# A change to a kernel

A Trainium2 kernel in raw Bass. Each change is traced through the code before it is run; then its result is given, and at the end why.

## The inputs

From the reference program:

~~~python
kernel_name = 'mk_conv_attn_hybrid_d4_conv_nhwc256_r4_5ef033'
~~~

The reference program's inputs, by name, type and shape:

~~~text
x: float32 [2, 16, 16, 64]
L0_conv_W_lk: float32 [64, 64]
L0_conv_W_rk: float32 [64, 64]
L0_conv_W_lv: float32 [64, 64]
L0_conv_W_rv: float32 [64, 64]
L0_conv_W_out: float32 [64, 64]
L0_conv_ln_agg_g: float32 [64]
L0_conv_ln_agg_b: float32 [64]
L0_conv_W1: float32 [64, 128]
L0_conv_b1: float32 [128]
L0_conv_W2: float32 [128, 64]
L0_conv_b2: float32 [64]
L0_conv_ln2_g: float32 [64]
L0_conv_ln2_b: float32 [64]
L1_conv_Wq: float32 [64, 64]
L1_conv_q_bias: float32 [64]
L1_conv_Wk: float32 [64, 64]
L1_conv_Wv: float32 [64, 64]
L1_conv_v_bias: float32 [64]
L1_conv_Wo: float32 [64, 64]
L1_conv_bo: float32 [64]
L2_attn_Wq: float32 [64, 512]
L2_attn_Wk: float32 [64, 512]
L2_attn_Wv: float32 [64, 512]
L2_attn_Wu: float32 [512, 64]
L2_attn_bu: float32 [64]
L2_ffn_Wr: float32 [64, 8]
L2_ffn_br: float32 [8]
L2_ffn_ln_g: float32 [8, 64]
L2_ffn_ln_b: float32 [8, 64]
L2_ffn_W1: float32 [8, 64, 256]
L2_ffn_b1: float32 [8, 256]
L2_ffn_W2: float32 [8, 256, 64]
L2_ffn_b2: float32 [8, 64]
L3_attn_norm_w: float32 [6, 64]
L3_attn_in_proj_w: float32 [6, 64, 256]
L3_attn_conv_w: float32 [6, 128, 4]
L3_attn_conv_b: float32 [6, 128]
L3_attn_x_proj_w: float32 [6, 128, 48]
L3_attn_dt_proj_w: float32 [6, 16, 128]
L3_attn_dt_proj_b: float32 [6, 128]
L3_attn_A_log: float32 [6, 128, 16]
L3_attn_D: float32 [6, 128]
L3_attn_out_proj_w: float32 [6, 128, 64]
L3_attn_norm_f_w: float32 [64]
L3_ffn_Wr: float32 [64, 8]
L3_ffn_br: float32 [8]
L3_ffn_W1: float32 [8, 64, 128]
L3_ffn_b1: float32 [8, 128]
L3_ffn_W2: float32 [8, 128, 64]
L3_ffn_b2: float32 [8, 64]
L3_ffn_gamma: float32 [64]
L3_ffn_beta: float32 [64]
~~~

## The kernel

This version passes the check below. Parts that the changes do not touch are left out, as marked.

~~~python
from contextlib import ExitStack
import numpy as np
import concourse.bass as bass
from concourse import mybir
F32 = mybir.dt.float32
BF16 = mybir.dt.bfloat16
ALU = mybir.AluOpType
ACT = mybir.ActivationFunctionType
AX = mybir.AxisListType
P = 128
B, GRID, D = 2, 16, 64
N = GRID * GRID
HALF = N // P
NG = HALF * B
H8 = 8
NE = 8
HID2 = 256
NL, DI, DS, RANK = 6, 128, 16, 16
SG = 4
NSG = DS // SG
UNITS = NL * B
# ... lines 22 to 26 left out
        kind=np.polynomial.Polynomial).coef)
# ... lines 28 to 35 left out
        self.at, self.size = {}, 0
# ... lines 37 to 39 left out
    def of(self, tensor, name, rows=P):
        a, n = self.at[name]
        return tensor[0:rows, a:a + n]
CONST = Columns([("ident", P), ("heads", P), ("pairs", P), ("rope", 4 * N),
                 ("fold", D), ("experts", 4 * P), ("before", NE * NE), ("pick", 32)])
W0 = Columns([("lk", P), ("lv", P), ("rk", P), ("rv", P), ("out", P), ("w1", P), ("w2", D), ("b1", 1)])
W1 = Columns([("q", P), ("qs", P), ("k", P), ("ks", P), ("v", P), ("o", 2 * D), ("qb", 1), ("qsb", 1)])
W2 = Columns([("q", 512), ("k", 512), ("v", 512), ("u", 4 * D)])
W3 = Columns([("wr", NE), ("w1", NE * HID2), ("w2", 2 * NE * D), ("b1", 2 * NE), ("g", NE), ("b", NE), ("b2", D)])
W5 = Columns([("wr", B * NE), ("w1", NE * P), ("w2", NE * D), ("b1", NE), ("b2", D)])
WM = Columns([("inu", P), ("cw", 2 * P), ("inz", P), ("xp", 112), ("dtw", P), ("out", D),
              ("alog", DS), ("cb", 1), ("dtb", 1), ("d", 1), ("norm", 1)])
ROWS = Columns([(n, D) for n in ("agg_g", "agg_b", "b2", "ln2_g", "ln2_b", "vb", "bo", "bu", "normf",
                                 "gamma", "beta")] + [("br2", NE), ("br3", NE)])
def hybrid(nc, x, const, w0, w1, w2, w3, w5, wm, rows, out):
    ctx = ExitStack()
# ... lines 56 to 61 stand in the diff
                sems[name] = ctx.enter_context(nc.semaphore(name))
            return sems[name]
        cst = sb("cst", [P, CONST.size])
        w0t, w1t, w2t = sb("w0t", [P, W0.size]), sb("w1t", [P, W1.size]), sb("w2t", [P, W2.size])
        w3t, w5t = sb("w3t", [P, W3.size]), sb("w5t", [P, W5.size])
        wmt = [sb(f"wmt{k}", [P, WM.size]) for k in range(2)]
        rowt = sb("rowt", [P, ROWS.size])
        X = sb("X", [P, HALF, B, D])
        Y = sb("Y", [P, HALF, B, D])
# ... lines 71 to 77 stand in the diff
        lnv = sb("lnv", [P, 9, NG])
        rstd = sb("rstd", [P, 9, NG])
# ... lines 80 to 82 left out
        pick_b = sb("pick_b", [P, 32], BF16)
        PS = ctx.enter_context(nc.psum_tensor("PS", [P, 8, 512], F32))
        ident = CONST.of(cst, "ident")
# ... lines 86 to 103 left out
        mlp_hid = big[:, 1280:1792].rearrange("p (b n) -> p b n", b=B)
# ... lines 105 to 114 left out
        qz = big[:, 20480:24576].rearrange("p (c j b n) -> p c j b n", c=4, j=2, b=B)
        kT = big[:, 10240:12288].rearrange("p (c b n) -> p c b n", c=4, b=B)
        v2 = big[:, 12288:14336].rearrange("p (a b e) -> p a b e", a=2, b=B)
        oT = big[:, 14336:16384].rearrange("p (c b n) -> p c b n", c=4, b=B)
        hid = big[:, 0:8192].rearrange("p (e b n) -> p e b n", e=16, b=B)
        w1g = big[:, 8192:10240]
        yT = big[:, 10496:12544].rearrange("p (e n) -> p e n", e=4)
        wT = big[0:NE, 12544:13056]
# ... lines 123 to 136 stand in the diff
        uc, gz, dt, dtu, yg = (two(n, [P, N]) for n in ("uc", "gz", "dt", "dtu", "yg"))
        sp_u, sp_m = two("sp_u", [P, N]), two("sp_m", [P, N])
        ht = two("ht", [P, N + 4])
        hs2 = two("hs2", [P, HALF, P])
        xds, stack = two("xds", [P, N]), two("stack", [P, N], BF16)
        rest = sb("rest", [96, N])
        wcv, alog, amat = two("wcv", [P, 2 * P]), two("alog", [P, DS]), two("amat", [P, DS])
        dmat = two("dmat", [P, P])
        ssq, msq, rms = two("ssq", [P, 2]), two("msq", [P, 2]), two("rms", [P, 2])
        hbias = two("hbias", [P, 1])
# ... lines 147 to 158 stand in the diff
        @block.sync
        def _(sp):
# ... lines 161 to 168 left out
            sp.dma_start(w1t[:], w1).then_inc(sem("ld_w1"), 16)
            sp.dma_start(w2t[:], w2).then_inc(sem("ld_w2"), 16)
            sp.dma_start(w3t[:], w3).then_inc(sem("ld_w3"), 16)
# ... lines 172 to 181 stand in the diff
                sp.dma_start(oview[:, a], Z[:, a]).then_inc(sem("stored"), 16)
            sp.wait_ge(sem("stored"), 16 * HALF)
        @block.tensor
        def _(pe):
            def to_T2(src, dst, ready, count, done):
                pe.wait_ge(sem(ready), count)
# ... lines 188 to 193 stand in the diff
            pe.wait_ge(sem("e_xTs"), 1)
            for t, name in enumerate(("lk", "rk", "lv", "rv")):
# ... lines 196 to 200 left out
                pe.wait_ge(sem("e_lkrk"), c + 1)
# ... lines 202 to 219 left out
            for a in range(HALF):
                last = pe.matmul(PS[:, 1, a * P:(a + 1) * P], edge_num[:, a * P:(a + 1) * P], W0.of(w0t, "out"),
# ... lines 222 to 230 stand in the diff
                    g = a * B + b
# ... lines 232 to 238 stand in the diff
            pe.wait_ge(sem("g_x"), 1)
# ... lines 240 to 288 left out
            for a in range(HALF):
                for b in range(B):
                    gr = a * B + b
                    for g in range(2):
                        last = pe.matmul(PS[:, 6, gr * D:(gr + 1) * D], opad[:, 2 * b + g, a * P:(a + 1) * P],
# ... lines 294 to 317 stand in the diff
                return last
# ... lines 319 to 326 stand in the diff
                return last
# ... lines 328 to 340 left out
            for a in range(HALF):
                for b in range(B):
                    g = a * B + b
# ... lines 344 to 358 stand in the diff
            last.then_inc(sem("x_wT"), 1)
# ... lines 360 to 365 left out
                        pe.wait_ge(sem("x_gelu"), e + 1)
# ... lines 367 to 371 left out
                    pe.wait_ge(sem("x_gelu"), 2 * NE)
# ... lines 373 to 389 left out
            def prep_in(u, k, b, layers):
# ... lines 391 to 434 stand in the diff
            def out_proj(u, k, b):
                pe.wait_ge(sem("m_gate"), u + 1)
# ... lines 437 to 439 left out
                last.then_inc(sem("m_hid"), 1)
            def pe_step(i, s, first=False, last=False):
                u = i * 4 + s
                k, b = (s // 2) % 2, s % 2
                nk, nb = ((s + 1) // 2) % 2, (s + 1) % 2
# ... lines 445 to 476 stand in the diff
            prep_transpose(0, 0, 0)
# ... lines 478 to 488 left out
            to_T2(Y, PS[:, 0, 0:N], "ln_norm", 7 * NG, "y_T")
            pe.wait_ge(sem("y_mean"), 1)
# ... lines 491 to 504 stand in the diff
                for b in range(B):
                    last = pe.matmul(PS[64 * b:64 * b + 64, 4, 0:N], w2w[:, b, e], hid5[:, e, b],
# ... lines 507 to 516 left out
        def _(v):
            def ln(j, src, dst, gain=None, shift=None):
# ... lines 519 to 527 left out
                if gain is not None:
                    v.wait_ge(sem("ld_rows"), 16)
                    v.wait_ge(sem("ln_norm"), (j + 1) * NG)
# ... lines 531 to 539 stand in the diff
# ... lines 540 to 549 left out
                                r.unsqueeze(2).to_broadcast([P, GRID, 2, GRID]), ALU.mult).then_inc(sem("e_lkrk"), 1)
# ... lines 551 to 576 left out
            v.tensor_tensor(b1e, W3.of(w3t, "b1"), PS[:, 2, 0:16], ALU.add).then_inc(sem("x_b1s"), 1)
            v.wait_ge(sem("e_out"), 1)
# ... lines 579 to 591 stand in the diff
# ... lines 592 to 641 left out
# ... lines 642 to 656 stand in the diff
# ... lines 657 to 661 left out
            v.wait_ge(sem("ln_norm"), 4 * NG)
            ln(4, Yg, Zg)
# ... lines 664 to 670 stand in the diff
            def softmax_shift(dst, src, top, n):
                chain(v.tensor_reduce(top, per(src, n), AX.X, ALU.max))
                chain(v.tensor_tensor(per(dst, n), per(src, n), over(top, n), ALU.subtract))
            def top2(mask, p, n, gt, eq):
                sh = [P, n, NE, NE]
                mine = per(p, n).unsqueeze(3).to_broadcast(sh)
# ... lines 677 to 683 stand in the diff
                chain(v.tensor_reduce(mask, view(gt), AX.X, ALU.add))
# ... lines 685 to 706 left out
            for pair in range(4):
# ... lines 708 to 710 left out
                if pair:
                    v.wait_ge(sem("x_yw"), 2 * pair)
                    v.tensor_tensor(yT[:, 0], yT[:, 0], yT[:, pair], ALU.add).then_inc(sem("x_yw"), 1)
            v.wait_ge(sem("x_out"), 1)
# ... lines 715 to 742 stand in the diff
                v.tensor_tensor(dtu[b][:], dt[b][:], uc[b][:], ALU.mult).then_inc(sem("m_dtu"), 1)
            def v_step(i, s, first=False, last=False):
                u = i * 4 + s
# ... lines 746 to 772 stand in the diff
# ... lines 773 to 788 left out
# ... lines 789 to 795 stand in the diff
# ... lines 796 to 838 left out
            v.wait_ge(sem("ln_out"), 6)
            v.tensor_tensor(Zg, Zg, Xg, ALU.add).then_inc(sem("result"), 1)
        @block.scalar
        def _(act):
# ... lines 843 to 854 left out
            for c in range(8):
                act.wait_ge(sem("e_shift"), c + 1)
                act.activation(strip(expd, c), strip(shifted, c), ACT.Exp, scale=8.0 ** -0.5)\
# ... lines 858 to 864 stand in the diff
            act.activation(small[:, 6:7], small[:, 5:6], ACT.Ln, bias=eps_t[:]).then_inc(sem("g_log"), 1)
# ... lines 866 to 886 left out
# ... lines 887 to 895 stand in the diff
            for c in range(2, 4):
                copy(oT[:, c].rearrange("p b n -> p (b n)"), PS[:, 4 + c]).then_inc(sem("a_oT"), 1)
# ... lines 898 to 900 left out
# ... lines 901 to 908 stand in the diff
                if pair >= 2:
                    act.wait_ge(sem("x_yw"), 2 * pair - 3)
# ... lines 911 to 923 left out
            def prep_ht(u, k, b):
                act.wait_ge(sem("m_tr"), u + 1)
                for c in range(2):
                    rows_ = slice(64 * c, 64 * c + 64)
# ... lines 928 to 940 stand in the diff
                act.wait_ge(sem("m_xds"), u + 1)
                act.activation(stack[b][0:96], xds[b][0:96], ACT.Copy).then_inc(sem("m_hi"), 1)
            def prep_softplus(u, k, b):
# ... lines 944 to 947 left out
                act.activation(sp_u[b][:], sp_u[b][:], ACT.Exp, scale=-1.0).then_inc(sem("m_u"), 1)
                act.wait_ge(sem("m_u"), u + 1)
# ... lines 950 to 960 stand in the diff
                    act.activation(alog[k][:], WM.of(wmt[k], "alog"), ACT.Exp).then_inc(sem("m_alog"), 1)
            def a_step(i, s, first=False, last=False):
                u = i * 4 + s
                k, b = (s // 2) % 2, s % 2
# ... lines 965 to 981 stand in the diff
            prep_norm(0, 0, 0, ("ln_norm", 6 * NG))
# ... lines 983 to 1000 left out
            for n, dst in enumerate((spr, spr, swt)):
# ... lines 1002 to 1009 stand in the diff
        @block.gpsimd
        def _(pool):
            for q, (_, bq, _) in enumerate(quadratics()):
                pool.memset(quad_t[:, q:q + 1], bq).then_inc(sem("consts0"), 1)
# ... lines 1014 to 1022 stand in the diff
                pool.tensor_tensor(strip(lvrv, c).rearrange("p a (x y) -> p a x y", y=GRID),
                                   l.unsqueeze(3).to_broadcast([P, GRID, 2, GRID]),
# ... lines 1025 to 1030 left out
                pool.memset(ht[b][:], 0.0).then_inc(sem("consts0"), 1)
            pool.memset(qz, 0.0).then_inc(sem("consts0"), 1)
# ... lines 1033 to 1040 left out
            for e in range(NE):
                pool.tensor_scalar(w1g[:, e * HID2:(e + 1) * HID2], W3.of(w3t, "w1")[:, e * HID2:(e + 1) * HID2],
# ... lines 1043 to 1049 stand in the diff
                    .then_inc(sem("m_wc"), 1)
            def prep_rates(i, s, k):
                pool.wait_ge(sem("m_alog"), i * 2 + s // 2 + 1)
# ... lines 1053 to 1059 stand in the diff
                    .then_inc(sem("m_msq"), 1)
                pool.wait_ge(sem("m_msq"), u + 1)
                pool.tensor_tensor(rms[b][:], msq[b][:], power_t[:].to_broadcast([P, 2]), ALU.pow)\
                    .then_inc(sem("m_rms"), 1)
                pool.wait_ge(sem("m_rms"), u + 1)
                sh = [P, HALF, 2, D]
                pool.tensor_tensor(hs2[b][:].rearrange("p a (c e) -> p a c e", c=2),
                                   Y[:, :, b].unsqueeze(2).to_broadcast(sh),
# ... lines 1068 to 1075 stand in the diff
                pool.wait_ge(sem("m_xds"), u + 1)
                pool.tensor_tensor(rest[:], xds[b][0:96], stack[b][0:96], ALU.subtract).then_inc(sem("m_split"), 1)
                pool.wait_ge(sem("m_split"), u * 3 + 1)
                pool.tensor_tensor(stack[b][32:64], rest[32:64], zero_t[32:64].to_broadcast([32, N]),
                                   ALU.add).then_inc(sem("m_split"), 1)
                pool.wait_ge(sem("m_split"), u * 3 + 2)
                pool.tensor_tensor(stack[b][64:96], rest[64:96], zero_t[64:96].to_broadcast([32, N]),
                                   ALU.add).then_inc(sem("m_split"), 1)
# ... lines 1084 to 1114 stand in the diff
    r = np.arange(P)
# ... lines 1116 to 1121 left out
    scale = 8.0 ** -0.5
# ... lines 1123 to 1143 left out
    col = lambda a: np.asarray(a).reshape(-1, 1)
# ... lines 1145 to 1153 left out
    w1 = packed(W1, {"q": diagonal(wq), "qs": diagonal(wq[:, swap]), "k": diagonal(wk), "ks": diagonal(wk[:, swap]),
                     "v": diagonal(wv), "o": wo_pad.reshape(P, -1), "qb": twice(col(qb)),
                     "qsb": twice(col(qb[swap]))})
    w2 = packed(W2, {"q": twice(i["L2_attn_Wq"]), "k": twice(i["L2_attn_Wk"]), "v": twice(i["L2_attn_Wv"]),
                     "u": np.asarray(i["L2_attn_Wu"]).reshape(4, P, D).transpose(1, 0, 2).reshape(P, -1)})
    flat = lambda w: np.asarray(w).transpose(1, 0, 2).reshape(np.asarray(w).shape[1], -1)
# ... lines 1160 to 1196 left out
~~~

## The check

Each version is built for the chip and then run in the instruction-level simulator with its race detector on. The run must end, and the outputs must be finite and agree with the reference within bounds. A version can fail by a data race, a semaphore race, a deadlock, NaN or inf, wrong values, a read of memory that it has not written, or a refusal by the build. The simulator fills memory that was never written with NaN and refuses most reads of bytes that still belong to an earlier tile. The race detector takes semaphore waits and drains, with what follows from them, as order. Queue order serves between TensorE's matmuls and transposes, except in the row-tile case below; on another engine it does not order a compute instruction's write after an earlier compute instruction's read, whatever the distance. It also counts as data races, when nothing orders them, two engines on one PSUM bank and 32-partition quadrant, reads included; two matmuls from different row tiles of one tiling mode into one bank and quadrant; and two Pool instructions in which different Q7 cores both read or both write the same 16 partitions, the cores being counted from each operand's start partition. A wait on an engine's compute instruction covers its earlier compute instructions. Most reads of SBUF or PSUM bytes last written under another tensor's name are refused, padding included.

## Change 1, to the kernel above

~~~diff
--- before.py
+++ after.py
@@ -56,6 +56,7 @@
     with ctx:
         def sb(name, shape, dt=F32):
             return ctx.enter_context(nc.sbuf_tensor(name, shape, dt))
+        spill = nc.dram_tensor("spill", (B, DS - SG, N), F32, kind="Internal").ap()
         sems = {}
         def sem(name):
             if name not in sems:
@@ -71,7 +72,6 @@
         Z = sb("Z", [P, HALF, B, D])
         T2a = sb("T2a", [P, N])
         T2b = sb("T2b", [P, N])
-        T2d = sb("T2d", [P, B, N])
         big = sb("big", [P, 6 * 4096])
         stats = sb("stats", [P, 9, NG, 6])
         mv = sb("mv", [P, 9, NG, 2])
@@ -123,14 +123,14 @@
         rt = lambda n, size: big[:, 13312 + n:13312 + n + size]
         hid5 = big[:, 0:4096].rearrange("p (e b n) -> p e b n", e=NE, b=B)
         w2w = big[:, 4096:5120].rearrange("p (b e c) -> p b e c", b=B, e=NE)
-        y_bank = (2, 3, 6, 7, 0, 1, 2, 3)
+        y_bank = (2, 6, 0, 2)
         y_ones, y_b2w = big[0:NE, 5120:5248], small[0:NE, 384:512]
         two = lambda name, shape, dt=F32: [sb(f"{name}{n}", shape, dt) for n in range(2)]
         halves = lambda at, n, inner: [big[:, at + n * t:at + n * (t + 1)].rearrange("p (s n) -> p s n", n=inner)
                                        for t in range(2)]
-        da = halves(0, DS * N, N)
-        dbu = halves(8192, SG * N, N)
-        hst = halves(10240, SG * N, N)
+        bsp = halves(0, (DS - SG) * N, N)
+        dbu = big[:, 8192:12288].rearrange("p (g s n) -> p g s n", g=NSG, s=SG)
+        hst = halves(12288, SG * N, N)
         hc = big[:, 16384:20480].rearrange("p (g s n) -> p g s n", g=NSG, s=SG)
         sp_q = halves(14336, 4 * N, N)
         sg, zs = two("sg", [P, 2, N]), two("zs", [P, N])
@@ -147,12 +147,15 @@
         half_t, power_t = sb("half_t", [P, 1]), sb("power_t", [P, 1])
         sqs = sb("sqs", [P, HALF, D])
         eps_t, zero_t, quad_t = sb("eps_t", [P, 1]), sb("zero_t", [P, 1]), sb("quad_t", [P, 4])
-        yps = [PS[:, 4 + b, 0:N] for b in range(B)]
-        zps = [PS[:, 4 + b, N:2 * N] for b in range(B)]
-        ups = PS[:, 6, 0:N]
-        Bv, Cv = (PS[:, t:t + 2].rearrange("p c (s n) -> p (c s) n", n=N) for t in (0, 2))
-        xd, dtp = PS[0:112, 7, 0:N], PS[:, 7, N:2 * N]
-        hidp, tr = PS[:, 7, 0:P].rearrange("p (a c) -> p a c", a=HALF), PS[:, 7, P:P + N]
+        da = [PS[:, 2 * t:2 * t + 2].rearrange("p c (s n) -> p (c s) n", n=N) for t in range(2)]
+        BCv = PS[:, 4:6].rearrange("p c (s n) -> p (c s) n", n=N)
+        yps = PS[:, 6, 0:N]
+        ups, xd = PS[:, 7, 0:N], PS[0:112, 7, 0:N]
+        tr, zps, dtp = (PS[:, 7, N:2 * N] for _ in range(3))
+        hidp = PS[:, 7, 0:P].rearrange("p (a c) -> p a c", a=HALF)
+        def pair_of(bank, c):
+            at = bank + 2 * (c // 2)
+            return PS[:, at:at + 2, (c % 2) * N:(c % 2 + 1) * N]
         def layer_loaded(eng, i, s):
             eng.wait_ge(sem(f"ld_wm{(s // 2) % 2}"), i * 16 + 16 * (s // 4 + 1))
         block = ctx.enter_context(nc.Block())
@@ -172,10 +175,18 @@
             for k in range(2):
                 sp.dma_start(wmt[k][:], wm[k]).then_inc(sem(f"ld_wm{k}"), 16)
             sp.dma_start(w5t[:], w5).then_inc(sem("ld_w5"), 16)
-            with sp.Fori(0, (NL - 2) // 2) as i:
-                for k in range(2):
-                    sp.wait_ge(sem("m_hid"), i * 4 + 2 * k + 2)
-                    sp.dma_start(wmt[k][:], wm[i * 2 + k + 2]).then_inc(sem(f"ld_wm{k}"), 16)
+            for u in range(UNITS):
+                n, b = u // 2 + 1, u % 2
+                if b == 1 and 2 <= n < NL:
+                    sp.wait_ge(sem("m_hid"), 2 * n - 2)
+                    sp.dma_start(wmt[n % 2][:], wm[n]).then_inc(sem(f"ld_wm{n % 2}"), 16)
+                sp.wait_ge(sem("m_xds"), u + 1)
+                sp.dma_start(spill[b], xds[b][SG:DS, :]).then_inc(sem("st_B"), 16)
+                sp.wait_ge(sem("st_B"), 16 * (u + 1))
+                for g in range(1, NSG):
+                    rows_of = spill[b, SG * (g - 1):SG * g].rearrange("s n -> (s n)")
+                    sp.dma_start(bsp[b][:, SG * (g - 1):SG * g].rearrange("p s n -> p (s n)"),
+                                 rows_of.partition_broadcast(P)).then_inc(sem(f"ld_B{b}{g}"), 16)
             sp.wait_ge(sem("result"), 1)
             oview = out.rearrange("b (a r) c d -> (r c) a b d", a=HALF)
             for a in range(HALF):
@@ -188,6 +199,11 @@
                 for a in range(HALF):
                     last = pe.transpose(dst[:, a * P:(a + 1) * P], half_tm(src, a), ident)
                 last.then_inc(sem(done), 1)
+            def by_batch(dst, weights, src):
+                for b in range(B):
+                    r = slice(64 * b, 64 * b + 64)
+                    last = pe.matmul(dst(b), weights(r), src[r], start=True, stop=True)
+                return last
             pe.wait_ge(sem("ld_x"), 16 * HALF)
             to_T2(X, PS[:, 0, 0:N], "ld_ident", 16, "e_xT")
             pe.wait_ge(sem("ld_w0"), 16)
@@ -222,9 +238,8 @@
                                  start=True, stop=True)
             last.then_inc(sem("e_out"), 1)
             to_T2(Y, PS[:, 2, 0:N], "ln_out", 2, "f0_T")
-            pe.wait_ge(sem("f0_Ts"), B)
-            pe.matmul(PS[:, 3], W0.of(w0t, "w1"), T2d[:].rearrange("p b n -> p (b n)"), start=True, stop=True)\
-                .then_inc(sem("f0_h"), 1)
+            pe.wait_ge(sem("f0_Ts"), 1)
+            by_batch(lambda b: PS[:, 5 + b, 0:N], lambda r: W0.of(w0t, "w1")[r], T2b).then_inc(sem("f0_h"), 1)
             pe.wait_ge(sem("f0_relu"), 1)
             for a in range(HALF):
                 for b in range(B):
@@ -232,7 +247,7 @@
                     last = pe.matmul(PS[:, 4, g * D:(g + 1) * D], mlp_hid[:, b, a * P:(a + 1) * P],
                                      W0.of(w0t, "w2"), start=True, stop=True)
             last.then_inc(sem("f0_y"), 1)
-            to_T2(X, PS[:, 5, 0:N], "ln_out", 4, "g_T")
+            to_T2(X, PS[:, 3, 0:N], "ln_out", 4, "g_T")
             pe.wait_ge(sem("g_stats"), 1)
             pe.matmul(PS[:, 6, 0:2], CONST.of(cst, "pairs"), small[:, 0:2], start=True, stop=True).then_inc(
                 sem("g_pair"), 1)
@@ -294,24 +309,26 @@
                                          wo[:, g], start=(g == 0), stop=(g == 1))
             last.then_inc(sem("r_out"), 1)
             to_T2(Y, PS[:, 7, 0:N], "ln_norm", 3 * NG, "a_T")
-            pe.wait_ge(sem("a_Ts"), B)
+            pe.wait_ge(sem("a_Ts"), 1)
             pe.wait_ge(sem("ld_w2"), 16)
-            both = T2d[:].rearrange("p b n -> p (b n)")
             for t, name in enumerate(("q", "k")):
                 for c in range(4):
-                    if t == 1:
-                        pe.wait_ge(sem("a_q"), 2 * c + 2)
-                    pe.matmul(PS[:, c], W2.of(w2t, name)[:, c * P:(c + 1) * P], both, start=True, stop=True)\
-                        .then_inc(sem("a_proj"), 1)
+                    last = by_batch(lambda b: pair_of(4 * t, c)[:, b],
+                                    lambda r: W2.of(w2t, name)[r, c * P:(c + 1) * P], T2b)
+                    if c % 2:
+                        last.then_inc(sem("a_proj"), 1)
+            pe.wait_ge(sem("a_q"), 8)
             for a in range(HALF):
                 for b in range(B):
-                    pe.matmul(PS[:, 4 + a * B + b], T2d[:, b, a * P:(a + 1) * P], W2.of(w2t, "v"),
+                    r = slice(64 * b, 64 * b + 64)
+                    pe.matmul(PS[:, a * B + b], T2b[r, a * P:(a + 1) * P], W2.of(w2t, "v")[r],
                               start=True, stop=True).then_inc(sem("a_v"), 1)
             def a_scores(i):
                 b, h = divmod(i, H8)
                 c = h // 2
                 if i == 0:
                     pe.wait_ge(sem("a_k"), 4)
+                    pe.wait_ge(sem("a_vs"), NG)
                 for a in range(2):
                     last = pe.matmul(PS[:, i % 2, a * N:(a + 1) * N], qz[:, c, h % 2, b, a * P:(a + 1) * P],
                                      kT[:, c, b], start=True, stop=True)
@@ -319,8 +336,6 @@
             def a_values(i):
                 b, h = divmod(i, H8)
                 c, j = h // 2, 64 * (h % 2)
-                if i == 0:
-                    pe.wait_ge(sem("a_vs"), NG)
                 for m in range(2):
                     last = pe.matmul(PS[j:j + 64, 4 + c, b * N:(b + 1) * N], v2[:, m, b, h * D:(h + 1) * D],
                                      probsT[:, i % 2, m], start=(m == 0), stop=(m == 1))
@@ -344,15 +359,16 @@
                     last = pe.matmul(PS[:, b, 32 + a * NE:32 + (a + 1) * NE], T2a[64 * b:64 * b + 64, a * P:(a + 1) * P],
                                      W3.of(w3t, "wr")[64 * b:64 * b + 64], start=True, stop=True)
             last.then_inc(sem("x_logit"), 1)
-            pe.wait_ge(sem("x_nTs"), B)
+            pe.wait_ge(sem("x_nTs"), 1)
             pe.wait_ge(sem("x_w1g"), NE)
             for e in range(2 * NE):
-                if e >= 4:
-                    pe.wait_ge(sem("x_gelu"), e - 3)
-                pe.matmul(PS[:, 4 + e % 4], w1g[:, e * P:(e + 1) * P], both, start=True, stop=True)\
-                    .then_inc(sem("x_h"), 1)
+                if e >= 4 and e % 2 == 0:
+                    pe.wait_ge(sem("x_gelu"), e - 2)
+                last = by_batch(lambda b: pair_of(4, e % 4)[:, b], lambda r: w1g[r, e * P:(e + 1) * P], T2b)
+                if e % 2:
+                    last.then_inc(sem("x_h"), 1)
             pe.wait_ge(sem("x_w"), 1)
-            pe.wait_ge(sem("x_gelu"), 13)
+            pe.wait_ge(sem("x_gelu"), 14)
             for g in range(NG):
                 a, b = divmod(g, B)
                 last = pe.transpose(PS[0:NE, 4, b * N + a * P:b * N + (a + 1) * P], rt(64 + g * NE, NE), ident)
@@ -391,44 +407,39 @@
                 pe.wait_ge(sem("m_ht"), u * 2 + 2)
                 pe.wait_ge(sem("m_wc"), layers)
                 pe.matmul(ups, wcv[k][:, 0:P], ht[b][:, 3:3 + N], start=True, stop=False)
-                pe.matmul(ups, wcv[k][:, P:2 * P], ht[b][:, 1:1 + N], start=False, stop=True).then_inc(sem("m_up"), 1)
-                pe.matmul(zps[b], WM.of(wmt[k], "inz", 64), ht[b][0:64, 3:3 + N], start=True, stop=True)\
+                pe.matmul(ups, wcv[k][:, P:2 * P], ht[b][:, 1:1 + N], start=False, stop=True)
+                pe.matmul(zps, WM.of(wmt[k], "inz", 64), ht[b][0:64, 3:3 + N], start=True, stop=True)\
                     .then_inc(sem("m_zp"), 1)
             def prep_x(u, k, b):
                 pe.wait_ge(sem("m_uc"), u + 1)
+                pe.wait_ge(sem("m_zs"), u + 1)
                 pe.matmul(xd, WM.of(wmt[k], "xp"), uc[b][:], start=True, stop=True).then_inc(sem("m_xd"), 1)
             def prep_dt(u, k, b):
                 pe.wait_ge(sem("m_xds"), u + 1)
                 pe.matmul(dtp, WM.of(wmt[k], "dtw")[96:112], xds[b][96:112], start=True, stop=True).then_inc(sem("m_dtp"), 1)
-            def spread_b(u, b, g):
-                if g is not None:
-                    if g == 0:
-                        pe.wait_ge(sem("m_stack"), u + 1)
-                    for c in range(SG // 2):
-                        for s in range(2):
-                            last = pe.matmul(PS[:, c, s * N:(s + 1) * N],
-                                             pick_b[0:96, SG * g + 2 * c + s:SG * g + 2 * c + s + 1]
-                                             .to_broadcast([96, P]), stack[b][0:96], start=True, stop=True)
-                    last.then_inc(sem("m_B"), 1)
+            def spread_b(u, b):
+                pe.wait_ge(sem("m_stack"), u + 1)
+                for c in range(SG // 2):
+                    for s in range(2):
+                        col = 2 * c + s
+                        last = pe.matmul(PS[:, 4 + c, s * N:(s + 1) * N],
+                                         pick_b[0:96, col:col + 1].to_broadcast([96, P]), stack[b][0:96],
+                                         start=True, stop=True)
+                last.then_inc(sem("m_B"), 1)
             def spread_c(u, b, g):
                 for c in range(SG // 2):
                     for s in range(2):
                         col = DS + SG * g + 2 * c + s
-                        last = pe.matmul(PS[:, 2 + c, s * N:(s + 1) * N],
+                        last = pe.matmul(PS[:, 4 + c, s * N:(s + 1) * N],
                                          pick_b[0:96, col:col + 1].to_broadcast([96, P]), stack[b][0:96],
                                          start=True, stop=True)
                 last.then_inc(sem("m_C"), 1)
-            def sum_first(u, k, b, half):
-                if half == 0:
-                    pe.wait_ge(sem("m_zs"), u + 1)
-                    pe.matmul(yps[b], dmat[k][:], uc[b][:], start=True, stop=False)
-                    pe.wait_ge(sem("m_pair"), u + 1)
-                for s in range(2 * half, 2 * half + 2):
-                    pe.matmul(yps[b], ident, hc[:, 0, s], start=False, stop=False)
+            def sum_skip(u, k, b):
+                pe.matmul(yps, dmat[k][:], uc[b][:], start=True, stop=False)
             def sum_y(u, b, g):
                 pe.wait_ge(sem("m_hc"), u * NSG + g + 1)
                 for s in range(SG):
-                    last = pe.matmul(yps[b], ident, hc[:, g, s], start=False,
+                    last = pe.matmul(yps, ident, hc[:, g, s], start=False,
                                      stop=(g == NSG - 1 and s == SG - 1))
                 if g == NSG - 1:
                     last.then_inc(sem("m_y"), 1)
@@ -445,32 +456,26 @@
                 pk = ((s - 1) // 2) % 2
                 if not first:
                     sum_y(u + -1, nb, NSG - 1)
-                    pe.wait_ge(sem("m_dbu"), u * NSG)
-                    pe.wait_ge(sem("m_hc"), u * NSG)
-                spread_b(u, b, 0)
-                spread_c(u, b, 0)
+                spread_b(u, b)
                 if not first:
                     out_proj(u + -1, pk, nb)
-                pe.wait_ge(sem("m_dbu"), u * NSG + 1)
-                spread_b(u, b, 1)
+                pe.wait_ge(sem("m_dbu0"), u + 1)
+                spread_c(u, b, 0)
+                sum_skip(u, k, b)
                 if not last:
                     prep_transpose(u + 1, nk, nb)
                 pe.wait_ge(sem("m_hc"), u * NSG + 1)
                 spread_c(u, b, 1)
-                pe.wait_ge(sem("m_dbu"), u * NSG + 2)
-                spread_b(u, b, 2)
                 if not last:
                     prep_in(u + 1, nk, nb, i * 2 + (s + 1) // 2 + 1)
+                sum_y(u, b, 0)
+                if not last:
+                    prep_x(u + 1, nk, nb)
                 pe.wait_ge(sem("m_hc"), u * NSG + 2)
                 spread_c(u, b, 2)
-                pe.wait_ge(sem("m_dbu"), u * NSG + 3)
-                spread_b(u, b, 3)
-                sum_first(u, k, b, 0)
-                if not last:
-                    prep_x(u + 1, nk, nb)
-                sum_first(u, k, b, 1)
                 if not last:
                     prep_dt(u + 1, nk, nb)
+                sum_y(u, b, 1)
                 pe.wait_ge(sem("m_hc"), u * NSG + 3)
                 spread_c(u, b, 3)
                 sum_y(u, b, 2)
@@ -491,14 +496,16 @@
             pe.wait_ge(sem("ld_w5"), 16)
             pe.matmul(PS[:, 1, 0:B * NE], small[:, 16:17].to_broadcast([P, P]), W5.of(w5t, "wr"),
                       start=True, stop=True).then_inc(sem("y_logit"), 1)
-            pe.wait_ge(sem("y_Ts"), B)
+            pe.wait_ge(sem("y_Ts"), 1)
             for e in range(NE):
-                if e == 5:
+                if e == 4:
                     pe.wait_ge(sem("y_shift"), 1)
-                if e >= 6:
-                    pe.wait_ge(sem("y_gelu"), e - 5)
-                pe.matmul(PS[:, y_bank[e]], W5.of(w5t, "w1")[:, e * P:(e + 1) * P], both,
-                          start=True, stop=True).then_inc(sem("y_h"), 1)
+                if e == 6:
+                    pe.wait_ge(sem("y_gelu"), 2)
+                last = by_batch(lambda b: pair_of(y_bank[e // 2], e % 2)[:, b],
+                                lambda r: W5.of(w5t, "w1")[r, e * P:(e + 1) * P], T2a)
+                if e % 2:
+                    last.then_inc(sem("y_h"), 1)
             pe.wait_ge(sem("y_w2w"), 2)
             for e in range(NE):
                 pe.wait_ge(sem("y_gelu"), e + 1)
@@ -531,9 +538,6 @@
                     v.tensor_tensor(dst, dst, row(gain), ALU.mult).then_inc(sem("ln_out"), 1)
                     v.wait_ge(sem("ln_out"), {0: 1, 1: 3, 7: 5}[j])
                     v.tensor_tensor(dst, dst, row(shift), ALU.add).then_inc(sem("ln_out"), 1)
-            def apart(src, done):
-                for b in range(B):
-                    v.tensor_copy(T2d[64 * b:64 * b + 64, b], src[64 * b:64 * b + 64]).then_inc(sem(done), 1)
             steps = [0]
             def chain(ins):
                 steps[0] += 1
@@ -579,13 +583,13 @@
             chain(v.tensor_tensor(Yg, Xg, PS[:, 1, 0:NG * D].rearrange("p (g c) -> p g c", g=NG), ALU.add))
             ln(0, Yg, Yg, "agg_g", "agg_b")
             v.wait_ge(sem("f0_T"), 1)
-            apart(PS[:, 2, 0:N], "f0_Ts")
+            v.tensor_copy(T2b[:], PS[:, 2, 0:N]).then_inc(sem("f0_Ts"), 1)
             chain(v.tensor_tensor(Yg, Yg, row("b2"), ALU.add))
             v.wait_ge(sem("f0_y"), 1)
             chain(v.tensor_tensor(Xg, Yg, PS[:, 4, 0:NG * D].rearrange("p (g c) -> p g c", g=NG), ALU.add))
             ln(1, Xg, Xg, "ln2_g", "ln2_b")
             v.wait_ge(sem("g_T"), 1)
-            xT = PS[:, 5, 0:N]
+            xT = PS[:, 3, 0:N]
             chain(v.bn_stats(stats[:, 8, 0], xT))
             chain(v.bn_aggr(mv[:, 8, 0], stats[:, 8, 0]))
             chain(v.tensor_copy(small[:, 0:1], mv[:, 8, 0, 0:1]))
@@ -642,15 +646,15 @@
             chain(v.tensor_tensor(Xg, Xg, PS[:, 6, 0:NG * D].rearrange("p (g c) -> p g c", g=NG), ALU.add))
             ln(2, Xg, Yg)
             v.wait_ge(sem("a_T"), 1)
-            apart(PS[:, 7, 0:N], "a_Ts")
+            v.tensor_copy(T2b[:], PS[:, 7, 0:N]).then_inc(sem("a_Ts"), 1)
             for c in range(4):
-                v.wait_ge(sem("a_proj"), c + 5)
-                v.tensor_copy(kT[:, c].rearrange("p b n -> p (b n)"), PS[:, c]).then_inc(sem("a_k"), 1)
+                v.wait_ge(sem("a_proj"), c // 2 + 3)
+                v.tensor_copy(kT[:, c], pair_of(4, c)).then_inc(sem("a_k"), 1)
             for a in range(HALF):
                 for b in range(B):
                     g = a * B + b
                     v.wait_ge(sem("a_v"), g + 1)
-                    v.tensor_copy(v2[:, a, b], PS[:, 4 + g]).then_inc(sem("a_vs"), 1)
+                    v.tensor_copy(v2[:, a, b], PS[:, g]).then_inc(sem("a_vs"), 1)
             attention(B * H8)
             v.wait_ge(sem("h_av"), 2 * B * H8)
             for c in range(2):
@@ -664,7 +668,7 @@
             v.wait_ge(sem("x_T"), 1)
             v.tensor_copy(T2a[:], PS[:, 2, 0:N]).then_inc(sem("x_Ts"), 1)
             v.wait_ge(sem("x_nT"), 1)
-            apart(PS[:, 3, 0:N], "x_nTs")
+            v.tensor_copy(T2b[:], PS[:, 3, 0:N]).then_inc(sem("x_nTs"), 1)
             per = lambda ap, n=NG: ap.rearrange("p (g e) -> p g e", g=n)
             def over(ap, n=NG):
                 return ap.unsqueeze(2).to_broadcast([P, n, NE])
@@ -677,7 +681,7 @@
                 other = per(p, n).unsqueeze(2).to_broadcast(sh)
                 view = lambda t: t.rearrange("p (g e j) -> p g e j", g=n, e=NE)
                 before = CONST.of(cst, "before").rearrange("p (e j) -> p e j", e=NE).unsqueeze(1).to_broadcast(sh)
-                v.tensor_tensor(view(gt), other, mine, ALU.is_gt).then_inc(sem("v_gt"), 1)
+                v.tensor_tensor(view(gt), other, mine, ALU.is_gt).then_inc(sem("consts0"), 1)
                 chain(v.tensor_tensor(view(eq), other, mine, ALU.is_equal))
                 chain(v.tensor_tensor(view(eq), view(eq), before, ALU.mult))
                 chain(v.tensor_tensor(gt, gt, eq, ALU.add))
@@ -715,28 +719,30 @@
             chain(v.tensor_tensor(Xg, Xg, PS[:, 7, 0:NG * D].rearrange("p (g c) -> p g c", g=NG), ALU.add))
             ln(5, Xg, Yg)
             v.wait_ge(sem("ln_norm"), 6 * NG)
+            v.memset(PS[:, 0:4].rearrange("p c (s n) -> p (c s) n", n=N)[:, :, 0:1], 0.0).then_inc(sem("consts0"), 1)
             def prep_uc(u, k, b):
                 v.wait_ge(sem("m_sig"), u * 2 + 1)
+                v.wait_ge(sem("m_zs"), u + 1)
                 v.scalar_tensor_tensor(uc[b][:], ups, WM.of(wmt[k], "cb"), sg[b][:, 0], ALU.add, ALU.mult)\
                     .then_inc(sem("m_uc"), 1)
             def gate(u, k, b):
                 v.wait_ge(sem("m_y"), u + 1)
                 v.wait_ge(sem("m_gz"), u + 1)
-                v.tensor_tensor(yg[b][:], yps[b], gz[b][:], ALU.mult).then_inc(sem("m_gate"), 1)
+                v.tensor_tensor(yg[b][:], yps, gz[b][:], ALU.mult).then_inc(sem("m_gate"), 1)
             def residual(u, b):
                 v.wait_ge(sem("m_hid"), u + 1)
                 v.tensor_tensor(Y[:, :, b], Y[:, :, b], hidp, ALU.add).then_inc(sem("m_res"), 1)
             def prep_dt(u, b):
                 for q in range(4):
                     cq = quadratics()[q][2]
-                    v.wait_ge(sem("m_q"), u * 4 + q + 1)
+                    v.wait_ge(sem("m_q"), u * 5 + q + 1)
                     if q > 0:
                         v.wait_ge(sem("m_poly"), u * 4 + q)
                     src = sp_u[b][:] if q == 0 else dt[b][:]
                     v.scalar_tensor_tensor(dt[b][:], sp_q[b][:, q], cq, src, ALU.add, ALU.mult)\
                         .then_inc(sem("m_poly"), 1)
                 v.wait_ge(sem("m_poly"), u * 4 + 4)
-                v.wait_ge(sem("m_relu"), u + 1)
+                v.wait_ge(sem("m_q"), u * 5 + 5)
                 v.tensor_tensor(dt[b][:], dt[b][:], sp_m[b][:], ALU.add).then_inc(sem("m_dt"), 1)
                 v.wait_ge(sem("m_dt"), u + 1)
                 v.wait_ge(sem("m_uc"), u + 1)
@@ -746,27 +752,29 @@
                 k, b = (s // 2) % 2, s % 2
                 nk, nb = ((s + 1) // 2) % 2, (s + 1) % 2
                 pk = ((s - 1) // 2) % 2
+                flat = lambda t: t.rearrange("p s n -> p (s n)")
                 prep_dt(u, b)
                 if not first:
                     gate(u + -1, pk, nb)
+                v.wait_ge(sem("m_B"), u + 1)
+                v.wait_ge(sem("m_dtu"), u + 1)
+                v.tensor_tensor(dbu[:, 0], dtu[b][:].unsqueeze(1).to_broadcast([P, SG, N]), BCv, ALU.mult)\
+                    .then_inc(sem("m_dbu0"), 1)
+                if not first:
+                    residual(u + -1, nb)
                 for g in range(NSG):
-                    v.wait_ge(sem("m_B"), u * NSG + g + 1)
                     if g == 0:
-                        v.wait_ge(sem("m_dtu"), u + 1)
-                    v.tensor_tensor(dbu[g % 2][:], dtu[b][:].unsqueeze(1).to_broadcast([P, SG, N]), Bv, ALU.mult)\
-                        .then_inc(sem("m_dbu"), 1)
-                    if g == 0 and not first:
-                        residual(u + -1, nb)
-                    v.wait_ge(sem("m_dbu"), u * NSG + g + 1)
+                        v.wait_ge(sem("m_dbu0"), u + 1)
+                    else:
+                        v.wait_ge(sem("m_dbu"), u * 3 + g)
                     v.wait_ge(sem("m_da"), u * NSG + g + 1)
-                    flat = lambda t: t.rearrange("p s n -> p (s n)")
-                    v.tensor_tensor_scan(flat(hst[g % 2][:]), flat(da[b][:, SG * g:SG * g + SG]),
-                                         flat(dbu[g % 2][:]), 0.0, ALU.mult, ALU.add).then_inc(sem("m_h"), 1)
-                    if g == 2 and not last:
-                        prep_uc(u + 1, nk, nb)
+                    v.tensor_tensor_scan(flat(hst[g % 2][:]), flat(da[g % 2]), flat(dbu[:, g]),
+                                         0.0, ALU.mult, ALU.add).then_inc(sem("m_h"), 1)
                     v.wait_ge(sem("m_h"), u * NSG + g + 1)
                     v.wait_ge(sem("m_C"), u * NSG + g + 1)
-                    v.tensor_tensor(hc[:, g], hst[g % 2][:], Cv, ALU.mult).then_inc(sem("m_hc"), 1)
+                    v.tensor_tensor(hc[:, g], hst[g % 2][:], BCv, ALU.mult).then_inc(sem("m_hc"), 1)
+                    if g == 1 and not last:
+                        prep_uc(u + 1, nk, nb)
             prep_uc(0, 0, 0)
             v_step(0, 0, first=True)
             with v.Fori(0, 2) as i:
@@ -789,7 +797,7 @@
             v.wait_ge(sem("y_T"), 1)
             chain(v.tensor_reduce(small[:, 15:16], PS[:, 0, 0:N], AX.X, ALU.add))
             v.tensor_scalar(small[:, 16:17], small[:, 15:16], 1.0 / N, None, ALU.mult).then_inc(sem("y_mean"), 1)
-            apart(PS[:, 0, 0:N], "y_Ts")
+            v.tensor_copy(T2a[:], PS[:, 0, 0:N]).then_inc(sem("y_Ts"), 1)
             lg, pr, wts, msk = (small[:, 32 + 16 * t:48 + 16 * t] for t in range(4))
             sc2, gt2, eq2 = small[:, 96:98], small[:, 128:256], small[:, 256:384]
             load, br = small[:, 100:108], ROWS.of(rowt, "br3")
@@ -858,7 +866,7 @@
                     .then_inc(sem("e_exp"), 1)
             root(0)
             act.wait_ge(sem("f0_h"), 1)
-            act.activation(mlp_hid.rearrange("p b n -> p (b n)"), PS[:, 3], ACT.Relu, bias=W0.of(w0t, "b1"))\
+            act.activation(mlp_hid, PS[:, 5:7, 0:N], ACT.Relu, bias=W0.of(w0t, "b1"))\
                 .then_inc(sem("f0_relu"), 1)
             root(1)
             act.wait_ge(sem("g_var"), 1)
@@ -887,9 +895,9 @@
             copy(opad[:, 2:4].rearrange("p g n -> p (g n)"), PS[:, 5]).then_inc(sem("r_oT"), 1)
             root(2)
             for c in range(4):
-                act.wait_ge(sem("a_proj"), c + 1)
+                act.wait_ge(sem("a_proj"), c // 2 + 1)
                 for j in range(2):
-                    copy(qz[64 * j:64 * j + 64, c, j].rearrange("p b n -> p (b n)"), PS[64 * j:64 * j + 64, c],
+                    copy(qz[64 * j:64 * j + 64, c, j], pair_of(0, c)[64 * j:64 * j + 64],
                          scale=D ** -0.5).then_inc(sem("a_q"), 1)
             attention(B * H8)
             act.wait_ge(sem("h_av"), 2 * B * H8)
@@ -901,8 +909,8 @@
             act.activation(rt(32, 32), rt(0, 32), ACT.Exp).then_inc(sem("x_exp"), 1)
             act.wait_ge(sem("x_b1s"), 1)
             for e in range(2 * NE):
-                act.wait_ge(sem("x_h"), e + 1)
-                act.activation(hid[:, e].rearrange("p b n -> p (b n)"), PS[:, 4 + e % 4], ACT.Gelu,
+                act.wait_ge(sem("x_h"), e // 2 + 1)
+                act.activation(hid[:, e], pair_of(4, e % 4), ACT.Gelu,
                                bias=b1e[:, e:e + 1]).then_inc(sem("x_gelu"), 1)
             for pair in range(4):
                 act.wait_ge(sem("x_wbc"), pair + 1)
@@ -928,13 +936,14 @@
                     act.activation(ht[b][rows_, 3 + c:3 + c + N], tr[rows_], ACT.Copy,
                                    scale=WM.of(wmt[k], "norm")[rows_]).then_inc(sem("m_ht"), 1)
             def prep_sig(u, k, b):
-                for s, (src, ready) in enumerate(((ups, "m_up"), (zps[b], "m_zp"))):
-                    act.wait_ge(sem(ready), u + 1)
+                act.wait_ge(sem("m_zp"), u + 1)
+                for s, src in enumerate((ups, zps)):
                     act.activation(sg[b][:, s], src, ACT.Tanh, scale=0.5, bias=hbias[k][:] if s == 0 else 0.0)\
                         .then_inc(sem("m_tanh"), 1)
+                    if s == 1:
+                        act.activation(zs[b][:], zps, ACT.Copy).then_inc(sem("m_zs"), 1)
                     act.wait_ge(sem("m_tanh"), u * 2 + s + 1)
                     act.activation(sg[b][:, s], sg[b][:, s], ACT.Copy, scale=0.5, bias=0.5).then_inc(sem("m_sig"), 1)
-                act.activation(zs[b][:], zps[b], ACT.Copy).then_inc(sem("m_zs"), 1)
             def prep_xd(u, k, b):
                 act.wait_ge(sem("m_xd"), u + 1)
                 act.activation(xds[b][0:112], xd, ACT.Copy).then_inc(sem("m_xds"), 1)
@@ -950,11 +959,14 @@
                 for q, (kq, bq, _) in enumerate(quadratics()):
                     act.activation(sp_q[b][:, q], sp_u[b][:], ACT.Square, scale=kq, bias=quad_t[:, q:q + 1])\
                         .then_inc(sem("m_q"), 1)
-                act.activation(sp_m[b][:], dtp, ACT.Relu, bias=dtb).then_inc(sem("m_relu"), 1)
-            def decay(u, k, b, states):
+                act.activation(sp_m[b][:], dtp, ACT.Relu, bias=dtb).then_inc(sem("m_q"), 1)
+            def decay(u, k, b, g, states=range(SG), behind=True):
+                if behind and states[0] == 0:
+                    act.wait_ge(sem("m_h"), u * NSG + g + -1)
                 for n in states:
-                    one = act.activation(da[b][:, n, 1:N], dt[b][:, 1:N], ACT.Exp, scale=amat[k][:, n:n + 1])
-                    if n % SG == SG - 1:
+                    col = SG * g + n
+                    one = act.activation(da[g % 2][:, n, 1:N], dt[b][:, 1:N], ACT.Exp, scale=amat[k][:, col:col + 1])
+                    if n == SG - 1:
                         one.then_inc(sem("m_da"), 1)
             def prep_weights(u, k, b):
                 if b == 0:
@@ -965,17 +977,23 @@
                 nk, nb = ((s + 1) // 2) % 2, (s + 1) % 2
                 act.wait_ge(sem("m_dt"), u + 1)
                 act.wait_ge(sem("m_a"), i * 2 + s // 2 + 1)
-                decay(u, k, b, range(DS if last else SG + 1))
+                decay(u, k, b, 0, behind=not first)
                 if not last:
                     if nb == 0:
                         layer_loaded(act, i, s + 1)
                     prep_norm(u + 1, nk, nb, ("ln_norm", 6 * NG) if first else None)
-                    decay(u, k, b, range(SG + 1, 2 * SG))
+                decay(u, k, b, 1, behind=not first)
+                if not last:
                     prep_weights(u + 1, nk, nb)
                     prep_ht(u + 1, nk, nb)
-                    decay(u, k, b, range(2 * SG, DS))
+                decay(u, k, b, 2)
+                if not last:
                     prep_sig(u + 1, nk, nb)
+                decay(u, k, b, 3, range(2))
+                if not last:
                     prep_xd(u + 1, nk, nb)
+                decay(u, k, b, 3, range(2, SG))
+                if not last:
                     prep_softplus(u + 1, nk, nb)
             act.wait_ge(sem("ld_wm0"), 16)
             prep_weights(0, 0, 0)
@@ -1002,8 +1020,8 @@
                 act.wait_ge(sem("y_shift"), n + 1)
                 act.activation(dst, slg, ACT.Exp).then_inc(sem("y_exp"), 1)
             for e in range(NE):
-                act.wait_ge(sem("y_h"), e + 1)
-                act.activation(hid5[:, e].rearrange("p b n -> p (b n)"), PS[:, y_bank[e]], ACT.Gelu,
+                act.wait_ge(sem("y_h"), e // 2 + 1)
+                act.activation(hid5[:, e], pair_of(y_bank[e // 2], e % 2), ACT.Gelu,
                                bias=W5.of(w5t, "b1")[:, e:e + 1]).then_inc(sem("y_gelu"), 1)
             act.preload_act_table_set("natural_log_exp_and_others")
             root(7)
@@ -1014,9 +1032,9 @@
             pool.memset(zero_t[:], 0.0).then_inc(sem("consts0"), 1)
             pool.memset(half_t[:], 0.5).then_inc(sem("consts0"), 1)
             pool.memset(power_t[:], -0.5).then_inc(sem("consts0"), 1)
-            pool.memset(T2d[:], 0.0).then_inc(sem("consts0"), 1)
             pool.memset(eps_t[:], EPS).then_inc(sem("consts"), 1)
             pool.wait_ge(sem("e_projs"), 2)
+            pool.wait_ge(sem("e_lkrk"), 8)
             for c in range(8):
                 l = proj[:, 2].rearrange("p (x a) -> p a x", a=GRID)[:, :, 2 * c:2 * c + 2]
                 r = proj[:, 3].rearrange("p (a y) -> p a y", a=GRID)
@@ -1043,7 +1061,7 @@
                                    W3.of(w3t, "g")[:, e:e + 1], None, ALU.mult).then_inc(sem("x_w1g"), 1)
             def prep_weights(i, s, k):
                 layer_loaded(pool, i, s)
-                pool.tensor_tensor(hbias[k][:], WM.of(wmt[k], "cb"), half_t[:], ALU.mult).then_inc(sem("m_hb"), 1)
+                pool.tensor_tensor(hbias[k][:], WM.of(wmt[k], "cb"), half_t[:], ALU.mult).then_inc(sem("consts0"), 1)
                 pool.tensor_tensor(wcv[k][:].rearrange("p (t n) -> p t n", t=2),
                                    WM.of(wmt[k], "inu").unsqueeze(1).to_broadcast([P, 2, P]),
                                    WM.of(wmt[k], "cw").rearrange("p (t n) -> p t n", t=2), ALU.mult)\
@@ -1053,7 +1071,7 @@
                 pool.tensor_tensor(amat[k][:], zero_t[:].to_broadcast([P, DS]), alog[k][:], ALU.subtract)\
                     .then_inc(sem("m_a"), 1)
                 pool.tensor_tensor(dmat[k][:], ident, WM.of(wmt[k], "d").to_broadcast([P, P]), ALU.mult)\
-                    .then_inc(sem("m_d"), 1)
+                    .then_inc(sem("consts0"), 1)
             def prep_scale(u, b):
                 pool.wait_ge(sem("m_ssq"), u * 2 + 2)
                 pool.tensor_tensor(msq[b][:], ssq[b][:], eps_t[:].to_broadcast([P, 2]), ALU.add)\
@@ -1068,8 +1086,8 @@
                                    rms[b][:].unsqueeze(2).unsqueeze(3).to_broadcast(sh), ALU.mult)\
                     .then_inc(sem("m_hs"), 1)
             def prep_gz(u, b):
-                pool.wait_ge(sem("m_stack"), u + 1)
                 pool.wait_ge(sem("m_zs"), u + 1)
+                pool.wait_ge(sem("m_sig"), u * 2 + 2)
                 pool.tensor_tensor(gz[b][:], zs[b][:], sg[b][:, 1], ALU.mult).then_inc(sem("m_gz"), 1)
             def prep_stack(u, b):
                 pool.wait_ge(sem("m_hi"), u + 1)
@@ -1084,31 +1102,42 @@
                 pool.wait_ge(sem("m_split"), u * 3 + 3)
                 pool.tensor_tensor(stack[b][64:96], rest[64:96], stack[b][64:96], ALU.subtract)\
                     .then_inc(sem("m_stack"), 1)
-            def pair_sum(u):
-                pool.wait_ge(sem("m_hc"), u * NSG + 2)
-                pool.tensor_tensor(hc[:, 0], hc[:, 0], hc[:, 1], ALU.add).then_inc(sem("m_pair"), 1)
-            def p_prep(i, s, pair=True):
-                u, k, b = i * 4 + s, (s // 2) % 2, s % 2
-                if b == 0:
-                    prep_weights(i, s, k)
-                prep_scale(u, b)
-                if b == 0:
-                    prep_rates(i, s, k)
-                if pair:
-                    pair_sum(u + -1)
-                prep_stack(u, b)
-                prep_gz(u, b)
+            def drive(i, s, g, first=False):
+                u, b = i * 4 + s, s % 2
+                if g == 1:
+                    pool.wait_ge(sem("m_stack"), u + 1)
+                    pool.wait_ge(sem("m_dtu"), u + 1)
+                pool.wait_ge(sem(f"ld_B{b}{g}"), i * 32 + 16 * (s // 2 + 1))
+                if not first:
+                    pool.wait_ge(sem("m_h"), u * NSG + g + 1 - NSG)
+                pool.tensor_tensor(dbu[:, g], dtu[b][:].unsqueeze(1).to_broadcast([P, SG, N]),
+                                   bsp[b][:, SG * (g - 1):SG * g], ALU.mult).then_inc(sem("m_dbu"), 1)
+            def p_step(i, s, first=False, last=False):
+                u, k, b = i * 4 + s + 1, ((s + 1) // 2) % 2, (s + 1) % 2
+                drive(i, s, 1, first)
+                if not last:
+                    prep_scale(u, b)
+                    if b == 0:
+                        prep_weights(i, s + 1, k)
+                drive(i, s, 2, first)
+                drive(i, s, 3, first)
+                if not last:
+                    if b == 0:
+                        prep_rates(i, s + 1, k)
+                    prep_gz(u, b)
+                    prep_stack(u, b)
             pool.wait_ge(sem("x_out"), 1)
-            for b in range(B):
-                pool.memset(da[b][:, :, 0:1], 0.0).then_inc(sem("consts0"), 1)
-            p_prep(0, 0, pair=False)
-            p_prep(0, 1)
+            prep_weights(0, 0, 0)
+            prep_scale(0, 0)
+            prep_rates(0, 0, 0)
+            prep_gz(0, 0)
+            prep_stack(0, 0)
+            p_step(0, 0, first=True)
             with pool.Fori(0, 2) as i:
-                for s in range(2, 6):
-                    p_prep(i, s)
-            for s in range(10, 12):
-                p_prep(0, s)
-            pair_sum(UNITS - 1)
+                for s in range(1, 5):
+                    p_step(i, s)
+            for s in range(9, 12):
+                p_step(0, s, last=(s == 11))
 def constants():
     c = np.zeros((P, CONST.size), np.float32)
     part = lambda name, rows=P: CONST.of(c, name, rows)
~~~

### Trace

1. Hunks in order:
- DRAM tensor `spill` (2,12,256) added; `T2d` dropped.
- `big` re-cut (`bsp`, `dbu`, `hst`); `da` moves to PSUM banks 0-3, `BCv` to 4-5, `yps` to 6, and `ups/xd/hidp/tr/zps/dtp` to 7; `pair_of` added.
- sync: weight loads unrolled, `st_B` spill and `ld_B{b}{g}` reloads added.
- PE: `by_batch` with K=64 for f0, q/k, x and y, and K=64 slices for v; `g_T` in bank 3; Mamba order rewritten.
- Vector: plain copies replace `apart`; a PSUM memset is added; `m_dbu0` and `m_q` have new counts.
- Scalar: paired reads; `decay` per group.
- Pool: `e_lkrk` wait, `drive`, `p_step`; some increments go to `consts0`.

2. Space in `big`. `bsp` covers 0..3072 and 3072..6144, `dbu` 8192..12288, `hst` 12288..14336, `sp_q` 14336..16384, `hc` 16384..20480. Nothing overlaps, and `T2d` returns 2 KiB per partition.

3. Do the K=64 matmuls put two row tiles in one bank? `pair_of(bank, c)[:, b]` gives bank `at + b`, so for q, b=0 takes even banks and b=1 odd banks. The v matmuls use bank a*2+b, the same parity. f0 uses 5 and 6; the later reversal of parity there is separated by long semaphore chains. y uses pairs (2,3), (6,7), (0,1), (2,3). In bank 7, within the Mamba stage, `zps` is K=64 at row 0, `dtp` is a K=16 tile at row 96, and the rest are K=128: different tiling modes. No such pair remains unordered.

4. Counts for the paired banks. `a_proj` rises at c=1 and 3: 1,2 for q and 3,4 for k; scalar waits `c // 2 + 1`, vector `c // 2 + 3`. v rewrites banks 0-3 after `a_q` 8 (4×2), and scores wait `a_vs` 4. For x, e=4 waits `x_gelu` 2 (banks 4,5 free), e=6 waits 4, and the transpose into bank 4 waits 14, so e=12,13 are read. For y, e=4 waits `y_shift`, after the bank 1 logits and, through `y_Ts`, bank 0; e=6 waits 2. All agree. Weights sliced to `r` match the former zero-padded product, since the other half multiplied zeros.

5. `da` banks. `decay(g)` waits `m_h` ≥ 4u+g-1. For u=1: g=0 needs 3 (scan 2 of unit 0, same buffer), g=1 needs 4, g=2 needs 5, g=3 needs 6. Each is the scan that last read that buffer. `m_da` rises on n=3 only, four per unit, also with g=3 split. Column 0 is zeroed by the vector memset, and scalar writes after `m_dt`, a later vector increment; the scan waits `m_da`, so the memset is ordered before its read too. The scan has one PSUM input, as has `hc`; the writes are fp32.

6. `BCv` banks. `spread_b(u)` follows `sum_y(u-1,3)`, which waits `m_hc` 4u. `spread_c` 0 waits `m_dbu0` u+1, and group g waits `m_hc` 4u+g. Vector waits `m_B`, then `m_C` 4u+g+1. PE and vector never share these banks unordered. `hst` write after read on vector: scan g+2 comes after vector's wait on `m_C` of g+1, which PE raised only after `m_hc` of g. Closed.

7. Bank 7, the crowded one. `out_proj(u-1)` waits `m_gate`; the gate follows `prep_dt(u)`, which waits `m_q` 5u+5, the Relu that last reads `dtp` (4 squares + 1). `prep_transpose(u+1)` comes after, through `prep_norm` and `prep_scale`; the residual wait in `prep_norm` is on lines left out. `prep_in` waits both `m_ht`. Could vector read `ups` while scalar reads `zps`? `v.wait_ge(sem("m_zs"), u + 1)` in `prep_uc` closes that. `prep_x` waits `m_uc` and `m_zs`, `prep_dt` waits `m_xds`. The zero region: `zps` with start=True clears the bank's bits only after the two `ups` matmuls ended. The Trainium skill says `first_mm` clears bits of the whole bank, not data, so `ups` stays intact.

8. Bank 6. `yps` opens at `sum_skip`, after `out_proj(u-1)` waited `m_gate`; g=0..3 accumulate with nothing else in that bank. Good.

9. Spill. The store waits `m_xds` u+1 and the reload waits `st_B` 16(u+1), meeting the skill's rule that only a completion semaphore orders dependent DMAs. Rows 4..15 land in 0..11, and group g reads 4(g-1)..4g. The `ld_B{b}{g}` wait at u=4i+s is 16(2i+s//2+1): u=0 16, u=6 (i=1,s=2) 64, u=11 96. Is `spill[b]` rewritten at u+2 before u's reloads end? `m_xds` u+3 follows `decay(u+1,3)`, waiting `m_h` 4u+6; scans g=1..3 of u needed `m_dbu`, hence `ld_B`. The same chain covers `xds`, `bsp` and `stack`.

10. `drive`. `m_dbu` rises three per unit; vector waits 3u+g. Overwriting `dbu[:, g]` waits `m_h` 4(u-1)+g+1. The last step of `prep_stack` runs on partitions 64:96 with other cores than a full-width op; `drive` g=1 waits `m_stack`, so no two cores meet on `stack`, `rest` or `zero_t`. `gz(u+2)` follows `m_sig`, itself behind `m_h` of step u+1, hence behind `gate(u)`.

11. Deadlock? Scan 3 needs scalar's second half of decay 3, behind `prep_xd(u+1)`, behind PE `prep_x`, behind vector `prep_uc` after `hc` 1. That `hc` needs `spread_c` 1, after `prep_transpose(u+1)`, after Pool `prep_scale`, after drive 1: no loop. PE `prep_dt` waits `m_xds`, which needs only scan 1. Sync at u=3 waits `m_hid` 2, made early in step 2; u=9 waits 8, made in step 8. The unit 9 spill is needed only in step 9.

12. The new `e_lkrk` 8 wait: vector makes eight increments; whether its loop waits on `lvrv` is in lines left out. `consts0` has no printed wait, so `v_gt`, `m_hb` and `m_d` may be merged; `dmat` is ordered by `m_stack`, `hbias` through `m_wc` and `m_zp`. The final-stage `w2w` writer, overlapping `bsp[1]`, is not printed either.

13. Nothing printed fails. The riskiest new access is vector's read of `ups` in bank 7 beside scalar's `zps` read, closed by the `m_zs` wait in `prep_uc`. The forecast is a pass, with residual doubt on unprinted waits.

Verdict before the run: it passes the check (chance of passing: 77 in 100).

### Result

The version passed the check. It also gave the right result on a Trainium2 chip.

## Why change 1 passed

A near version failed with a data race:

~~~text
RaceCondition: Serialization hazard (Pool instruction with Q7 core 0 reading SBUF partitions 64-79 then Pool instruction with Q7 core 4 reading SBUF partitions 64-79): the earlier instruction is Pool instruction #63 and engine Pool is only synchronized with Pool instructions through #62 when the current instruction issues; two Q7 cores both reading, or both writing, the same 16 SBUF partitions at the same time can corrupt data and hang the Pool engine (seen on trn2 hardware). Make the Pool engine wait for the earlier instruction's completion before it issues the current one.
Earlier instruction:
[cut]
~~~

From that version to this one:

~~~diff
--- before.py
+++ after.py
@@ -1106,4 +1106,5 @@
                 u, b = i * 4 + s, s % 2
                 if g == 1:
+                    pool.wait_ge(sem("m_stack"), u + 1)
                     pool.wait_ge(sem("m_dtu"), u + 1)
                 pool.wait_ge(sem(f"ld_B{b}{g}"), i * 32 + 16 * (s // 2 + 1))
~~~

The place that could most easily break is the hand-over on Pool from `prep_stack(u, b)` to the next `drive(i, s, 1, first)`. The last instruction of `prep_stack` reads `rest[64:96]` and `stack[b][64:96]`. By the settled rule the cores count from the operand's start partition, so core 0 reads partitions 64-79 there. The multiply in `drive` reads `dtu[b]` over all 128 partitions from 0, so core 4 reads 64-79.

The check's own rule makes two such Pool instructions a race unless the first is waited for. `pool.wait_ge(sem("m_stack"), u + 1)` does that: `m_stack` is raised by exactly that subtract, and `u + 1` is its count for the unit.

The near version lacks only this line. Its message names core 0, then core 4, on partitions 64-79, and says Pool is synchronized through #62 when #63 is the earlier instruction. That fits the wait `u * 3 + 3` on `m_split`, which covers the add before the subtract; so #63 is likely the subtract and the later instruction likely the multiply of `drive` g=1 (the message is cut). `m_dtu` does not help: its printed chain runs through scalar, vector and PE and does not pass unit u's increment of `m_stack`. The three 32-row steps inside `prep_stack` are separated by their own `m_split` waits.

The trace in hindsight. Step 10 decided it: "`drive` g=1 waits `m_stack`, so no two cores meet" is the guard that the near run tests. Its list of tensors, `stack`, `rest` or `zero_t`, misplaces the hazard: the message counts partitions, and the multiply in `drive` reads `dtu[b]` and `bsp[b]`, none of those three. Step 13 ranked `ups` in bank 7 as the riskiest access instead; that risk is closed by `m_zs`, but no run shows it failing.

Step 11 is false in "`m_xds`, which needs only scan 1": `prep_xd` also waits `m_xd`, which needs `m_uc`, issued after the g=1 multiply into `hc`. The count `m_h` 4u+2 stays right, and no loop appears.

Steps 7 and 12 rested on left-out lines: the residual wait in `prep_norm`, the eight `e_lkrk` increments and the writer of `w2w`. The pass settles these for this program.

To carry over. When Pool work on a slice starting at partition 32 or 64 is followed by a full-width Pool instruction, check that a Pool wait that covers the slice instruction, or an explicit drain, stands between them, since waits on other engines need not cover it.
